# A change to a kernel

A Trainium2 kernel in raw Bass. Each change is traced through the code before it is run; then its result is given, and at the end why.

## The inputs

From the reference program:

~~~python
kernel_name = 'mk_decoder_postln_d1_seqx_r8_54f964'
~~~

The reference program's inputs, by name, type and shape:

~~~text
x: float32 [8, 128, 512]
ctx_4096: float32 [8, 128, 512]
L0_attn_w_qkv: float32 [512, 6144]
L0_attn_w_o: float32 [4096, 512]
L0_xattn_Wq: float32 [512, 4096]
L0_xattn_Wk: float32 [512, 1024]
L0_xattn_Wv: float32 [512, 1024]
L0_xattn_Wo: float32 [4096, 512]
L0_xattn_q_norm_w: float32 [128]
L0_xattn_k_norm_w: float32 [128]
L0_ffn_w1q: float32 [1376, 128]
L0_ffn_a1: float32 [2, 512]
L0_ffn_b1: float32 [1376, 2]
L0_ffn_w3q: float32 [1376, 128]
L0_ffn_a3: float32 [2, 512]
L0_ffn_b3: float32 [1376, 2]
L0_ffn_w2q: float32 [512, 344]
L0_ffn_a2: float32 [2, 1376]
L0_ffn_b2: float32 [512, 2]
~~~

## The kernel

This version passes the check below. Parts that the changes do not touch are left out, as marked.

~~~python
from contextlib import ExitStack
import numpy as np
import concourse.bass as bass
from concourse import mybir
F32 = mybir.dt.float32
F32R = mybir.dt.float32r
ACT = mybir.ActivationFunctionType
ALU = mybir.AluOpType
AX = mybir.AxisListType
P = 128
B = 8
S = 128
D = 512
NC = D // P
HD = 128
G = 8
HPG = 4
STEPS = G * B
TOK = B * S
HALF = TOK // 2
SCALE = float(HD) ** -0.5
RMS_EPS = 1e-6
LN_EPS = 1e-5
FF = 1376
QF = FF // 4
# ... lines 26 to 31 stand in the diff
def need(eng, sem, count):
    if isinstance(count, int) and count <= 0:
        return
    eng.wait_ge(sem, count)
def live(g, b, shift):
    return not isinstance(g, int) or 0 <= B * g + b + shift < STEPS
def build(nc, t):
    with ExitStack() as top:
        def alloc(scope, name, shape, dt=F32):
            return scope.enter_context(nc.sbuf_tensor(name, shape, dt))
        def sem(name):
            return top.enter_context(nc.semaphore(name))
        acc = alloc(top, "acc", [P, B, D])
        ident = alloc(top, "ident", [P, P])
# ... lines 46 to 55 left out
        ps = top.enter_context(nc.psum_tensor("ps", [P, 8, 512], F32))
        attn = ExitStack()
        xH = alloc(attn, "xH", [P, NC, TOK], F32R)
        xL = alloc(attn, "xL", [P, NC, TOK], F32R)
        cH = alloc(attn, "cH", [P, NC, TOK], F32R)
        cL = alloc(attn, "cL", [P, NC, TOK], F32R)
        QH = alloc(attn, "QH", [P, 2, HPG, HALF], F32R)
        QL = alloc(attn, "QL", [P, 2, HPG, HALF], F32R)
        KHL = alloc(attn, "KHL", [P, 2, 2, 2 * S], F32R)
        VH = alloc(attn, "VH", [P, 4, 2, HD], F32R)
        VL = alloc(attn, "VL", [P, 4, 2, HD], F32R)
        wqH = alloc(attn, "wqH", [P, HPG, NC, HD], F32R)
        wqL = alloc(attn, "wqL", [P, HPG, NC, HD], F32R)
        wkH = alloc(attn, "wkH", [P, NC, 2 * HD], F32R)
        wkL = alloc(attn, "wkL", [P, NC, 2 * HD], F32R)
        woH = alloc(attn, "woH", [P, HPG, D], F32R)
        woL = alloc(attn, "woL", [P, HPG, D], F32R)
        rawq = alloc(attn, "rawq", [P, 2, NC, HD])
        rawko = alloc(attn, "rawko", [P, HPG * D])
        pr = alloc(attn, "pr", [P, HPG, 2 * S])
        PH = alloc(attn, "PH", [P, 2, HPG * S], F32R)
        PL = alloc(attn, "PL", [P, 2, HPG * S], F32R)
        OH = alloc(attn, "OH", [P, 2, HPG * S], F32R)
# ... lines 79 to 92 left out
        sq = alloc(only2, "sq", [P, HALF])
        junk = alloc(only2, "junk", [P, 2, HD])
        kss = alloc(only2, "kss", [P, 2, 2])
        kms = alloc(only2, "kms", [P, 2])
        krs = alloc(only2, "krs", [P, 2])
        qms = alloc(only2, "qms", [P, HPG])
# ... lines 99 to 124 stand in the diff
        def pair(name):
            return [sem(f"{name}{a}") for a in range(2)]
        q_done, kv_done, kt_done, sc_done = pair("q_done"), pair("kv_done"), pair("kt_done"), pair("sc_done")
        pt_done, pv_done, o_done = pair("pt_done"), pair("pv_done"), pair("o_done")
        sq_done = sem("sq_done")
        act_kv, act_k, act_p, act_exp, act_q, act_o = (pair(n) for n in (
            "act_kv", "act_k", "act_p", "act_exp", "act_q", "act_o"))
        dve_v, dve_k, dve_max, dve_p, dve_rs, dve_q, dve_o, dve_y = (pair(n) for n in (
            "dve_v", "dve_k", "dve_max", "dve_p", "dve_rs", "dve_q", "dve_o", "dve_y"))
        dve_bias, dve_add, dve_nm, dve_qms = sem("dve_bias"), sem("dve_add"), sem("dve_nm"), sem("dve_qms")
        pool_p = pair("pool_p")
        pool_kms, pool_krs, pool_k, pool_q = sem("pool_kms"), sem("pool_krs"), sem("pool_k"), sem("pool_q")
        in_q = [sem(f"in_q{i}") for i in range(2)]
        in_kv, in_o, in_bias = sem("in_kv"), sem("in_o"), sem("in_bias")
        in_x = [sem(f"in_x{i}") for i in range(2 * NC)]
        in_acc, in_w = sem("in_acc"), sem("in_w")
        in_c = [sem(f"in_c{i}") for i in range(2)]
        act_wq, act_wkv, act_wo = sem("act_wq"), sem("act_wkv"), sem("act_wo")
        pool_wq, pool_wo, dve_wkv, dve_wo = sem("pool_wq"), sem("pool_wo"), sem("dve_wkv"), sem("dve_wo")
        act_x, dve_x, act_c, pool_c = sem("act_x"), sem("dve_x"), sem("act_c"), sem("pool_c")
        z_id, id_ok, half_ok, ones_ok, qkw_ok = sem("z_id"), sem("id_ok"), sem("half_ok"), sem("ones_ok"), sem("qkw_ok")
# ... lines 146 to 154 stand in the diff
        lora2_done, ff_tt2H, ff_tt2L = sem("lora2_done"), sem("ff_tt2H"), sem("ff_tt2L")
        ff_hsH, ff_hsL, down_done, ff_y = sem("ff_hsH"), sem("ff_hsL"), sem("down_done"), sem("ff_y")
        l3_bn, l3_mv, l3_ve, l3_rs, l3_ok, out_ok = (sem(n) for n in ("l3_bn", "l3_mv", "l3_ve", "l3_rs", "l3_ok", "out_ok"))
        def steps(eng, a, step, last):
            for s in range(-4, B):
                step(a, s // B, s % B)
            with eng.Fori(1, G - 1) as g:
                for b in range(B):
# ... lines 163 to 168 stand in the diff
        @block.sync
        def _(sp):
            def load_q(w, m, first=False):
                if not first:
                    need(sp, pool_wq, HPG * w + m - 1)
                sp.dma_start(rawq[:, m % 2], t["wq"][w, m]).then_inc(in_q[m % 2], 16)
# ... lines 175 to 185 left out
            for i in range(2 * NC):
                n, c = i // NC, i % NC
                cols = slice(n * HALF, (n + 1) * HALF)
# ... lines 189 to 212 left out
            def load_context(j):
                need(sp, pool_c, j - 1)
                sp.dma_start(rawc[:, j % 2], t["cT"][j // 2][:, (j % 2) * HALF:(j % 2 + 1) * HALF]).then_inc(in_c[j % 2], 16)
            load_context(0)
            load_context(1)
            group(0, G - 1, G - 1, True)
            for j in range(2, 2 * NC):
                load_context(j)
# ... lines 221 to 239 stand in the diff
            sp.wait_ge(out_ok, 16 * B)
        @block.tensor
        def _(pe):
            def parts(lH, lL, rH, rL):
                return ((lH, rH), (lH, rL), (lL, rH))
            def project_q(a, g, b):
                gq, half, m = q_block(g, b)
                n = B * g + b + 4
                s = B * g + b
# ... lines 249 to 256 stand in the diff
                    need(pe, dve_lnt, B)
# ... lines 258 to 264 stand in the diff
                need(pe, dve_qms, n)
                for i in range(HPG):
                    mm = pe.matmul(ps[:, B_T, i:i + 1], sq[:, i * S:(i + 1) * S], ones[:, :], start=i == 0,
                                   stop=i == HPG - 1, skip_group_check=True)
                mm.then_inc(sq_done, 1)
            def project_kv(a, g, b):
                s2 = B * g + b + 2
                bb_ = (b + 2) % B
                if bb_ == 0:
                    need(pe, dve_wkv, g + (b + 2) // B + G * a + 1)
                need(pe, dve_v[a], s2)
                if a == 0 and isinstance(g, int) and s2 == 0:
                    pe.wait_ge(dve_x, NC)
                if a == 1 and isinstance(g, int) and s2 == 0:
                    need(pe, pool_c, 2 * NC)
                    need(pe, dve_lnt, B)
                tiles = ((xH, xL),) if a == 0 else ((cH, cL), (xH, xL))
                for j, (sH, sL) in enumerate(tiles):
                    for c in range(NC):
                        tok = slice(bb_ * S, (bb_ + 1) * S)
                        for i, (l, r) in enumerate(parts(sH[:, c, tok], sL[:, c, tok], wkH[:, c, :], wkL[:, c, :])):
                            mm = pe.matmul(ps[:, B_P1, j * 2 * HD:(j + 1) * 2 * HD], l, r,
                                           start=c == 0 and i == 0, stop=c == NC - 1 and i == 2)
                mm.then_inc(kv_done[a], 1)
            def turn_keys(a, g, b):
                s1 = B * g + b + 1
                par = (b + 1) % 2
                if a == 0:
# ... lines 293 to 299 stand in the diff
                mm.then_inc(kt_done[a], 1)
            def scores(a, g, b):
                s = B * g + b
                half, tok = b // 4, slice((b % 4) * S, (b % 4 + 1) * S)
# ... lines 304 to 308 left out
                for h in range(HPG):
                    out = ps[:, B_S + h // 2, h % 2 * 256:h % 2 * 256 + 256]
                    if a == 0:
                        pe.matmul(out, QH[:, half, h, tok], KHL[:, b % 2, :, 0:n], start=True, stop=False,
                                  skip_group_check=True)
                        mm = pe.matmul(out[:, 0:n], QL[:, half, h, tok], KHL[:, b % 2, 0, 0:n], start=False, stop=True,
                                       skip_group_check=True)
# ... lines 316 to 329 left out
            def weigh_values(a, g, b):
# ... lines 331 to 335 left out
                for j in range(a + 1):
                    for i, (l, r) in enumerate(parts(VH[:, v, j], VL[:, v, j], PH[:, j, :], PL[:, j, :])):
                        mm = pe.matmul(ps[:, B_O, :], l, r, start=j == 0 and i == 0, stop=j == a and i == 2)
                mm.then_inc(pv_done[a], 1)
            def project_out(a, g, b):
# ... lines 341 to 344 left out
                for h in range(HPG):
# ... lines 346 to 348 left out
                    for i, (l, r) in enumerate(parts(OH[:, par, tok], OL[:, par, tok], woH[:, h], woL[:, h])):
                        mm = pe.matmul(ps[:, B_Y, :], l, r, start=h == 0 and i == 0, stop=h == HPG - 1 and i == 2)
                mm.then_inc(o_done[a], 1)
            def turn_norm(b):
                need(pe, ln_ok[0], b + 1)
                need(pe, dve_k[0], min(b + STEPS - 4 + 1, STEPS))
                need(pe, dve_q[0], STEPS)
                need(pe, dve_lnt, b)
# ... lines 357 to 369 stand in the diff
                if last and live(g, b, -2):
                    project_out(a, g, b)
                if live(g, b, -1):
# ... lines 373 to 375 left out
                if a == 1 and live(g, b, 4):
                    first = isinstance(g, int) and g < 0
                    if not first:
# ... lines 379 to 389 stand in the diff
            pe.wait_ge(id_ok, 1)
# ... lines 391 to 423 stand in the diff
                    cols = slice(k * P, k * P + rows)
                    tok = slice(n * HALF, (n + 1) * HALF)
                    need(pe, ff_mid, u - 1)
                    for i in range(2):
                        out = ps[0:rows, 2 * (u % 2) + i, :]
                        for j, (l, r) in enumerate(parts(wgH[:, i, cols], wgL[:, i, cols], xsH[:, tok], xsL[:, tok])):
# ... lines 430 to 438 stand in the diff
                tok = slice(b * S, (b + 1) * S)
                if b % 4 == 0:
                    need(pe, ff_hsL, 3 * (b // 4 + 1))
                    need(pe, ff_tt2L, b // 4 + 1)
                need(pe, ff_y, b - 1)
                for k in range(3):
                    rows = KT[k]
# ... lines 446 to 450 left out
        def _(act):
            def high(out, src, scale=1.0):
                return act.activation(out, src, ACT.Copy, scale=scale)
            def split_wq(w, m):
                need(act, in_q[m % 2], 16 * (2 * w + m // 2 + 1))
                high(wqH[:, m], rawq[:, m % 2]).then_inc(act_wq, 1)
            def split_wkv(w):
                need(act, in_kv, 16 * (w + 1))
                high(wkH[:, :, :], rawko[:, 0:NC * 2 * HD].rearrange("p (c n) -> p c n", c=NC)).then_inc(act_wkv, 1)
            def split_wo(w):
# ... lines 461 to 466 stand in the diff
                if live(g, b, 1):
                    need(act, kv_done[a], s + 2)
                    kv = ps[:, B_P1, 0:(a + 1) * 2 * HD].rearrange("p (j n) -> p j n", n=2 * HD)
                    v, par = (b + 1) % 4, (b + 1) % 2
                    high(VH[:, v, 0:a + 1], kv[:, :, HD:2 * HD])
                    if a == 0:
                        act.activation(kraw[:, par, 0:1], kv[:, :, 0:HD], ACT.Copy).then_inc(act_kv[0], 1)
# ... lines 474 to 488 left out
                if live(g, b, 0):
                    need(act, dve_max[a], s + 1)
                    half = b // 4
                    for h in range(HPG):
# ... lines 493 to 495 left out
                        else:
                            x = act.activation(pr[:, h, :], ps[:, B_S + h // 2, (h % 2) * 256:(h % 2 + 1) * 256], ACT.Exp,
                                               bias=nbias[:, h:h + 1], scale=qsc[:, half, h, b % 4:b % 4 + 1],
                                               accum_out=sums[:, h:h + 1])
                    x.then_inc(act_exp[a], 1)
# ... lines 501 to 510 stand in the diff
                    need(act, lnt_done, c + 1)
                    high(xH[:, :, c * S:(c + 1) * S], ps[:, B_P0, :].rearrange("p (c n) -> p c n", c=NC)).then_inc(act_lnt, 1)
                if live(g, b, -1):
# ... lines 514 to 519 stand in the diff
                if b == 6 and refill:
                    need(act, kv_done[a], s + 2)
                    split_wkv(w + 1)
                if live(g, b, 1):
                    need(act, kt_done[a], s + 2)
                    n, par = S * (a + 1), (b + 1) % 2
                    high(KHL[:, par, 0, 0:n], ps[:, B_P0, 0:n], 1.0 if a == 0 else qkw[:, 0:1]).then_inc(act_k[a], 1)
# ... lines 527 to 530 left out
            def split_x(n):
                for c in range(NC):
                    cols = slice(n * HALF, (n + 1) * HALF)
                    act.wait_ge(in_x[n * NC + c], 16)
                    high(xH[:, c, cols], xraw[:, c, cols]).then_inc(act_x, 1)
# ... lines 536 to 538 left out
            split_x(1)
            split_wq(0, 2)
            split_wq(0, 3)
# ... lines 542 to 562 stand in the diff
                    rows = KT[k % 3]
# ... lines 564 to 581 stand in the diff
                return dve.tensor_tensor(out, src, f32(hi), ALU.subtract)
            def split_wkv(w):
                need(dve, act_wkv, w + 1)
                low(wkL[:, :, :], rawko[:, 0:NC * 2 * HD].rearrange("p (c n) -> p c n", c=NC), wkH[:, :, :]).then_inc(dve_wkv, 1)
            def norm_stats(a, b):
                dve.bn_stats(bn6[:, b, :], acc[:, b, :]).then_inc(ln_bn[a], 1)
                need(dve, ln_bn[a], b + 1)
                dve.bn_aggr(mv[:, b, :], bn6[:, b, :]).then_inc(ln_mv[a], 1)
                need(dve, ln_mv[a], b + 1)
                dve.tensor_scalar(ve[:, b:b + 1], mv[:, b, 1:2], LN_EPS, None, ALU.add).then_inc(ln_ve[a], 1)
            def norm_apply(a, b):
# ... lines 593 to 598 stand in the diff
                if live(g, b, 1):
                    need(dve, act_kv[a], s + 2)
                    kv = ps[:, B_P1, 0:(a + 1) * 2 * HD].rearrange("p (j n) -> p j n", n=2 * HD)
                    v = (b + 1) % 4
                    low(VL[:, v, 0:a + 1], kv[:, :, HD:2 * HD], VH[:, v, 0:a + 1]).then_inc(dve_v[a], 1)
                if live(g, b, 0):
# ... lines 605 to 617 left out
                    else:
# ... lines 619 to 624 left out
                        dve.tensor_tensor(nbias[:, :], nmax[:, :], qsc[:, b // 4, :, b % 4], ALU.mult).then_inc(dve_max[1], 1)
                if live(g, b, -1):
                    need(dve, act_p[a], s)
                    for j in range(a + 1):
                        x = low(PL[:, j], ps[:, B_T + j, :], PH[:, j])
# ... lines 630 to 635 stand in the diff
                        low(woL[:, h], rawko[:, h * D:(h + 1) * D], woH[:, h]).then_inc(dve_wo, 1)
                if live(g, b, 0):
                    need(dve, act_exp[a], s + 1)
                    need(dve, pool_p[a], s)
                    dve.reciprocal(rsum[:, :], sums[:, :]).then_inc(dve_rs[a], 1)
                if live(g, b, 4):
# ... lines 642 to 651 stand in the diff
                    low(xL[:, :, c * S:(c + 1) * S], ps[:, B_P0, :].rearrange("p (c n) -> p c n", c=NC),
                        xH[:, :, c * S:(c + 1) * S]).then_inc(dve_lnt, 1)
# ... lines 654 to 664 stand in the diff
                if isinstance(g, int) and s - 2 >= STEPS - B and live(g, b, -2):
                    need(dve, dve_y[a], s - 1)
                    norm_stats(a, s - 2 - (STEPS - B))
                if a == 1 and live(g, b, 4):
                    need(dve, sq_done, s + 5)
                    need(dve, pool_q, s + 4)
                    dve.tensor_scalar(qms[:, :], ps[:, B_T, 0:HPG], HD * RMS_EPS, None, ALU.add).then_inc(dve_qms, 1)
                if live(g, b, 1):
                    need(dve, act_k[a], s + 2)
                    n, par = S * (a + 1), (b + 1) % 2
                    if a == 0:
                        low(KHL[:, par, 1, 0:n], ps[:, B_P0, 0:n], KHL[:, par, 0, 0:n]).then_inc(dve_k[0], 1)
                    else:
                        dve.scalar_tensor_tensor(out=KHL[:, par, 1, 0:n], in0=ps[:, B_P0, 0:n], scalar=qkw[:, 0:1],
                                                 in1=f32(KHL[:, par, 0, 0:n]), op0=ALU.mult, op1=ALU.subtract).then_inc(dve_k[1], 1)
            def split_x(n):
                for c in range(NC):
                    cols = slice(n * HALF, (n + 1) * HALF)
                    need(dve, act_x, n * NC + c + 1)
                    low(xL[:, c, cols], xraw[:, c, cols], xH[:, c, cols]).then_inc(dve_x, 1)
# ... lines 685 to 742 stand in the diff
                    dve.tensor_tensor(acc[:, b, :], ps[:, 6 + b % 2, :], acc[:, b, :], ALU.add).then_inc(ff_y, 1)
                    need(dve, ff_y, b + 1)
                    dve.bn_stats(bn6[:, b, :], acc[:, b, :]).then_inc(l3_bn, 1)
# ... lines 746 to 748 left out
                    dve.tensor_scalar(ve[:, b:b + 1], mv[:, b, 1:2], LN_EPS, None, ALU.add).then_inc(l3_ve, 1)
# ... lines 750 to 755 left out
        def _(pool):
            def low(out, src, hi):
                return pool.tensor_tensor(out, src, f32(hi), ALU.subtract)
# ... lines 759 to 761 left out
            def step(a, g, b):
# ... lines 763 to 792 left out
                if a == 1 and live(g, b, 4):
                    _, half, m = q_block(g, b)
# ... lines 795 to 808 left out
            for m in range(HPG):
                split_wq(0, m)
# ... lines 811 to 819 stand in the diff
                    rows = KT[k % 3]
                    need(pool, ff_mid, u + 1)
                    src = mid[0:rows, u % 3]
                    out = hs[0:rows, k % 3]
                    if k < 3:
                        if n == 1:
                            need(pool, ff_hsL, k + 1)
                        pool.tensor_copy(out, src).then_inc(ff_hs, 1)
# ... lines 828 to 833 left out
def kernel(x, ctx_4096, L0_attn_w_qkv, L0_attn_w_o, L0_xattn_Wq, L0_xattn_Wk, L0_xattn_Wv, L0_xattn_Wo,
# ... lines 835 to 838 left out
    def arr(v):
        return np.asarray(v)
# ... lines 841 to 853 left out
    def hidden_tiles(w):
        out = np.zeros(w.shape[:-1] + (NT, P), w.dtype)
        for k in range(NT):
# ... lines 857 to 878 stand in the diff
    t = {n: nc.dram_tensor(f"in_{n}", v.shape, F32, kind="ExternalInput").ap() for n, v in data.items()}
    t["out"] = nc.dram_tensor("out", (B, S, D), F32, kind="ExternalOutput").ap()
# ... lines 881 to 883 left out
~~~

## The check

Each version is built for the chip and then run in the instruction-level simulator with its race detector on. The run must end, and the outputs must be finite and agree with the reference within bounds. A version can fail by a data race, a semaphore race, a deadlock, NaN or inf, wrong values, a read of memory that it has not written, or a refusal by the build. The simulator fills memory that was never written with NaN and refuses most reads of bytes that still belong to an earlier tile. The race detector takes semaphore waits and drains, with what follows from them, as order. Queue order serves between TensorE's matmuls and transposes, except in the row-tile case below; on another engine it does not order a compute instruction's write after an earlier compute instruction's read, whatever the distance. It also counts as data races, when nothing orders them, two engines on one PSUM bank and 32-partition quadrant, reads included; two matmuls from different row tiles of one tiling mode into one bank and quadrant; and two Pool instructions in which different Q7 cores both read or both write the same 16 partitions, the cores being counted from each operand's start partition. A wait on an engine's compute instruction covers its earlier compute instructions. Most reads of SBUF or PSUM bytes last written under another tensor's name are refused, padding included.

## Change 1, to the kernel above

~~~diff
--- before.py
+++ after.py
@@ -26,6 +26,10 @@
 KT = [128, 128, QF - 256]
 NT = 4 * len(KT)
 LORA = 0.5
+FF_STEPS = {STEPS: (0, 1, 2, 3), STEPS + 1: (4, 5)}
+FF_XS = {STEPS - 2: (0, 1), STEPS - 1: (2, 3), STEPS: (4, 5), STEPS + 1: (6,), STEPS + 2: (7,)}
+FF_TURN = {1: 6, 3: 7}
+FF_LORA = 6
 B_S, B_T, B_O, B_Y, B_P0, B_P1 = 0, 2, 4, 5, 6, 7
 def f32(ap):
     return ap.bitcast(F32)
@@ -99,26 +103,30 @@
         qsc = alloc(only2, "qsc", [P, 2, HPG, HPG])
         only2.close()
         attn.close()
-        x2T = alloc(top, "x2T", [P, NC, TOK])
-        xs = alloc(top, "xs", [P, B, P])
-        xsH = alloc(top, "xsH", [P, TOK], F32R)
-        xsL = alloc(top, "xsL", [P, TOK], F32R)
         wraw = alloc(top, "wraw", [P, 2, NT * P])
         wgH = alloc(top, "wgH", [P, 2, NT * P], F32R)
         wgL = alloc(top, "wgL", [P, 2, NT * P], F32R)
-        braw = alloc(top, "braw", [P, 2, NT * P])
-        bb = alloc(top, "bb", [P, 2, NT * P], F32R)
-        apad = alloc(top, "apad", [P, NC, P])
         w2raw = alloc(top, "w2raw", [P, 3, D])
         w2H = alloc(top, "w2H", [P, 3, D], F32R)
         w2L = alloc(top, "w2L", [P, 3, D], F32R)
-        a2pad = alloc(top, "a2pad", [P, NT, P])
+        apad = alloc(top, "apad", [P, NC, P])
+        xs = alloc(top, "xs", [P, B, P])
+        tt = alloc(top, "tt", [P, TOK], F32R)
+        x2T = alloc(top, "x2T", [P, NC, TOK])
+        xsH = alloc(top, "xsH", [P, TOK], F32R)
+        xsL = alloc(top, "xsL", [P, TOK], F32R)
+        tt2 = alloc(top, "tt2", [P, TOK], F32R)
         b2raw = alloc(top, "b2raw", [P, D])
         bb2 = alloc(top, "bb2", [P, D], F32R)
-        tt = alloc(top, "tt", [P, TOK], F32R)
-        tt2 = alloc(top, "tt2", [P, TOK], F32R)
+        braw = alloc(top, "braw", [P, 2, NT * P])
+        bb = alloc(top, "bb", [P, 2, NT * P], F32R)
+        a2raw = alloc(top, "a2raw", [P, NT, P])
+        a2A = alloc(top, "a2A", [P, NT, P], F32R)
+        a2B = alloc(top, "a2B", [P, NT, P], F32R)
         gate = alloc(top, "gate", [P, 2, HALF])
         mid = alloc(top, "mid", [P, 3, HALF])
+        midH = alloc(top, "midH", [P, 2, HALF], F32R)
+        midL = alloc(top, "midL", [P, 2, HALF], F32R)
         hs = alloc(top, "hs", [P, 3, HALF])
         hsH = alloc(top, "hsH", [P, 3, TOK], F32R)
         hsL = alloc(top, "hsL", [P, 3, TOK], F32R)
@@ -146,9 +154,9 @@
         ln_bn, ln_mv, ln_ve, ln_rs, ln_ok = pair("ln_bn"), pair("ln_mv"), pair("ln_ve"), pair("ln_rs"), pair("ln_ok")
         lnt_done, act_lnt, dve_lnt = sem("lnt_done"), sem("act_lnt"), sem("dve_lnt")
         in_ff = [sem(f"in_ff{i}") for i in range(7)]
-        zero_b = sem("zero_b")
         ff_xs, ff_t_done, ff_x2T, ff_xsH, ff_xsL = sem("ff_xs"), sem("ff_t_done"), sem("ff_x2T"), sem("ff_xsH"), sem("ff_xsL")
         ff_wH, ff_wL, ff_w2H, ff_w2L = sem("ff_wH"), sem("ff_wL"), sem("ff_w2H"), sem("ff_w2L")
+        zero_a2, ff_a2H, ff_a2L, ff_midH, ff_midL = (sem(n) for n in ("zero_a2", "ff_a2H", "ff_a2L", "ff_midH", "ff_midL"))
         ff_bH, ff_bL, ff_b2H, ff_b2L = sem("ff_bH"), sem("ff_bL"), sem("ff_b2H"), sem("ff_b2L")
         lora_done, ff_ttH, ff_ttL = sem("lora_done"), sem("ff_ttH"), sem("ff_ttL")
         up_done, ff_gate, ff_mid, ff_hs = sem("up_done"), sem("ff_gate"), sem("ff_mid"), sem("ff_hs")
@@ -163,6 +171,10 @@
                     step(a, g, b)
             for s in range(STEPS - B, last):
                 step(a, s // B, s % B)
+        def q_bank(g, b):
+            return (B_P0, B_Y, B_O, B_S)[b - 4] if isinstance(g, int) and g < 0 else B_P0
+        def turn_banks(b):
+            return (B_P0, B_P1) if b % 2 == 0 or b == 7 else (B_S, B_S + 1)
         def q_block(g, b):
             return g + (b + 4) // B, (b + 4) // 4 % 2, b % 4
         block = top.enter_context(nc.Block())
@@ -221,19 +233,18 @@
             with sp.Fori(G, 2 * G - 1) as w:
                 group(1, w, w, True)
             group(1, 2 * G - 1, G - 1, False)
-            need(sp, o_done[1], STEPS)
-            need(sp, dve_y[1], STEPS)
-            need(sp, zero_b, 1)
+            need(sp, kv_done[1], STEPS)
             for i in range(2):
                 sp.dma_start(wraw[:, i], t["w13"][i]).then_inc(in_ff[i], 16)
+            for i in range(2):
+                sp.dma_start(braw[:, i], t["b13"][i]).then_inc(in_ff[3], 16)
             sp.dma_start(apad[:, :, :], t["apad"]).then_inc(in_ff[2], 16)
-            for q in range(4):
-                for i in range(2):
-                    sp.dma_start(braw[32 * q + 2 * i:32 * q + 2 * i + 2, i, :], t["b13"][i]).then_inc(in_ff[3], 16)
-                sp.dma_start(b2raw[32 * q:32 * q + 2, :], t["b2T"]).then_inc(in_ff[4], 16)
-            sp.dma_start(a2pad[:, :, :], t["a2pad"]).then_inc(in_ff[5], 16)
             for k in range(3):
                 sp.dma_start(w2raw[0:KT[k], k, :], t["w2T"][128 * k:128 * k + KT[k], :]).then_inc(in_ff[6], 16)
+            need(sp, sc_done[1], STEPS)
+            sp.dma_start(b2raw[:, :], t["b2T"]).then_inc(in_ff[4], 16)
+            need(sp, o_done[1], STEPS)
+            sp.dma_start(a2raw[:, :, :], t["a2pad"]).then_inc(in_ff[5], 16)
             for b in range(B):
                 need(sp, l3_ok, b + 1)
                 sp.dma_start(t["out"][b], acc[:, b, :]).then_inc(out_ok, 16)
@@ -249,8 +260,8 @@
                 if half == 0:
                     need(pe, pool_wq, HPG * (gq + G * a) + m + 1)
                 need(pe, dve_k[a], s + 1)
-                if isinstance(g, int) and s < 0:
-                    need(pe, dve_q[a], n)
+                if isinstance(g, int) and n == 4:
+                    need(pe, dve_q[a], 4)
                 if a == 0 and isinstance(g, int) and n in (0, 4):
                     pe.wait_ge(dve_x, NC * (1 + half))
                 if a == 1 and isinstance(g, int) and n in (0, 4):
@@ -258,7 +269,7 @@
                 for c in range(NC):
                     for i, (l, r) in enumerate(parts(wqH[:, m, c], wqL[:, m, c], xH[:, c, half * HALF:(half + 1) * HALF],
                                                      xL[:, c, half * HALF:(half + 1) * HALF])):
-                        mm = pe.matmul(ps[:, B_P0, :], l, r, start=c == 0 and i == 0, stop=c == NC - 1 and i == 2)
+                        mm = pe.matmul(ps[:, q_bank(g, b), :], l, r, start=c == 0 and i == 0, stop=c == NC - 1 and i == 2)
                 mm.then_inc(q_done[a], 1)
             def square_sums(n):
                 need(pe, act_q[1], n + 1)
@@ -293,7 +304,10 @@
                     need(pe, act_kv[0], s1 + 1)
                 else:
                     need(pe, pool_k, s1 + 1)
-                need(pe, dve_q[a], B * g + b + 5 if live(g, b, 4) else STEPS)
+                if isinstance(g, int) and g < 0:
+                    need(pe, dve_q[a], 1)
+                else:
+                    need(pe, dve_q[a], B * g + b + 5 if live(g, b, 4) else STEPS)
                 for j in range(a + 1):
                     src = kraw[:, par, 0] if a == 0 else kn[:, j]
                     mm = pe.transpose(ps[:, B_P0, j * S:(j + 1) * S], src, ident[:, :])
@@ -357,13 +371,39 @@
                 for c in range(NC):
                     mm = pe.transpose(ps[:, B_P0, c * P:(c + 1) * P], acc[:, b, c * P:(c + 1) * P], ident[:, :])
                 mm.then_inc(lnt_done, 1)
+            def turn_x2(b):
+                need(pe, ff_xs, b + 1)
+                if b == 0:
+                    need(pe, dve_k[1], STEPS)
+                    need(pe, dve_v[1], STEPS)
+                    need(pe, act_exp[1], STEPS)
+                need(pe, ff_xsL, b - 1 if b < 7 else b)
+                one, two = turn_banks(b)
+                for c in range(NC):
+                    pe.transpose(ps[:, one, c * P:(c + 1) * P], acc[:, b, c * P:(c + 1) * P], ident[:, :])
+                pe.transpose(ps[:, two, 0:P], xs[:, b, :], ident[:, :]).then_inc(ff_t_done, 1)
+            def lora_in(n):
+                pe.wait_ge(in_ff[2], 16)
+                need(pe, ff_x2T, B // 2 * (n + 1))
+                need(pe, dve_o[1] if n == 0 else dve_y[1], STEPS)
+                for c in range(NC):
+                    mm = pe.matmul(ps[:, B_O + n, :], apad[:, c, :], x2T[:, c, n * HALF:(n + 1) * HALF],
+                                   start=c == 0, stop=c == NC - 1)
+                mm.then_inc(lora_done, 1)
             def step(a, g, b):
+                static = isinstance(g, int)
+                s = B * g + b
                 if live(g, b, 0):
                     scores(a, g, b)
                 if live(g, b, -1):
                     turn_probs(a, g, b)
+                if static and s == -2:
+                    project_kv(a, g, b)
                 if live(g, b, 4):
                     project_q(a, g, b)
+                if a == 1 and static:
+                    for c in FF_STEPS.get(s, ()):
+                        turn_x2(c)
                 if a == 0 and isinstance(g, int) and B * g + b >= STEPS - 4:
                     turn_norm(B * g + b - (STEPS - 4))
                 last = isinstance(g, int) and B * g + b >= STEPS - 4
@@ -379,11 +419,13 @@
                         square_sums(B * g + b + 4)
                     elif b > 4:
                         square_sums(b - 5)
+                if static and s == -1:
+                    project_kv(a, g, b)
                 if live(g, b, 1):
                     if a == 0 and isinstance(g, int) and STEPS - 4 <= B * g + b:
                         need(pe, dve_lnt, B * g + b - (STEPS - 4) + 1)
                     turn_keys(a, g, b)
-                if live(g, b, 2):
+                if live(g, b, 2) and not (static and s < 0):
                     project_kv(a, g, b)
                 if a == 1 and isinstance(g, int) and (g, b) == (-1, B - 1):
                     square_sums(3)
@@ -391,33 +433,25 @@
             pe.wait_ge(ones_ok, 1)
             steps(pe, 0, step, STEPS + 4)
             steps(pe, 1, step, STEPS + 2)
-            for b in range(B):
-                need(pe, ln_ok[1], b + 1)
-                need(pe, ff_xs, b + 1)
-                need(pe, ff_x2T, 2 * (b - 1))
-                need(pe, ff_xsL, b - 1)
-                for c in range(NC):
-                    pe.transpose(ps[:, b % 2, c * P:(c + 1) * P], acc[:, b, c * P:(c + 1) * P], ident[:, :])
-                pe.transpose(ps[:, 2 + b % 2, 0:P], xs[:, b, :], ident[:, :]).then_inc(ff_t_done, 1)
-            pe.wait_ge(in_ff[2], 16)
-            for n in range(2):
-                need(pe, ff_x2T, 8 + 8 * n)
-                for c in range(NC):
-                    mm = pe.matmul(ps[:, 4 + n, :], apad[:, c, :], x2T[:, c, n * HALF:(n + 1) * HALF],
-                                   start=c == 0, stop=c == NC - 1)
-                mm.then_inc(lora_done, 1)
-            pe.wait_ge(in_ff[5], 16)
+            lora_in(0)
             pe.wait_ge(ff_wL, 2)
             pe.wait_ge(ff_bL, 2)
-            pe.wait_ge(ff_xsL, B)
-            def lora2(n, k):
+            def lora2(u):
+                n, k = u // NT, u % NT
                 rows = KT[k % 3]
-                need(pe, ff_mid, n * NT + k + 1)
-                mm = pe.matmul(ps[:, 4 + n, :], a2pad[0:rows, k, :], mid[0:rows, (n * NT + k) % 3, :],
-                               start=k == 0, stop=k == NT - 1)
-                mm.then_inc(lora2_done, 1)
+                need(pe, ff_midL, u + 1)
+                if u == 0:
+                    pe.wait_ge(ff_a2L, 1)
+                for i, (l, r) in enumerate(((a2A, midH), (a2B, midL))):
+                    x = pe.matmul(ps[:, B_O + n, :], l[0:rows, k, :], r[0:rows, u % 2, :],
+                                  start=k == 0 and i == 0, stop=False, skip_group_check=True)
+                if k < NT - 1:
+                    x.then_inc(lora2_done, 1)
+                else:
+                    x.then_inc(lora2_done, 1)
             for n in range(2):
                 need(pe, ff_ttL, n + 1)
+                need(pe, ff_xsL, B // 2 * (n + 1))
                 for k in range(NT):
                     u = n * NT + k
                     rows = KT[k % 3]
@@ -430,9 +464,14 @@
                             pe.matmul(out, l, r, start=j == 0, stop=False)
                         mm = pe.matmul(out, bb[:, i, cols], tt[:, tok], start=False, stop=True)
                     mm.then_inc(up_done, 1)
-                    if k >= 1:
-                        lora2(n, k - 1)
-                lora2(n, NT - 1)
+                    if u >= 2:
+                        lora2(u - 2)
+                    if u in FF_TURN:
+                        turn_x2(FF_TURN[u])
+                    if u == FF_LORA:
+                        lora_in(1)
+            lora2(2 * NT - 2)
+            lora2(2 * NT - 1)
             pe.wait_ge(ff_w2L, 1)
             pe.wait_ge(ff_b2L, 1)
             for b in range(B):
@@ -461,6 +500,12 @@
                 need(act, in_o, 16 * (w + 1))
                 for h in range(HPG):
                     high(woH[:, h], rawko[:, h * D:(h + 1) * D]).then_inc(act_wo, 1)
+            def take_x2(b):
+                one, two = turn_banks(b)
+                need(act, ff_t_done, b + 1)
+                act.activation(x2T[:, :, b * S:(b + 1) * S], ps[:, one, :].rearrange("p (c n) -> p c n", c=NC),
+                               ACT.Copy).then_inc(ff_x2T, 1)
+                high(xsH[:, b * S:(b + 1) * S], ps[:, two, 0:P]).then_inc(ff_xsH, 1)
             def step(a, g, b):
                 s = B * g + b
                 w = g + G * a
@@ -501,10 +546,10 @@
                 if live(g, b, 4):
                     _, half, m = q_block(g, b)
                     need(act, q_done[a], s + 5)
-                    x = high(QH[:, half, m], ps[:, B_P0, :], SCALE if a == 0 else 1.0)
+                    x = high(QH[:, half, m], ps[:, q_bank(g, b), :], SCALE if a == 0 else 1.0)
                     if a == 1:
                         need(act, sq_done, s + 4)
-                        x = act.activation(sq[:, :], ps[:, B_P0, :], ACT.Square)
+                        x = act.activation(sq[:, :], ps[:, q_bank(g, b), :], ACT.Square)
                     x.then_inc(act_q[a], 1)
                 if a == 0 and isinstance(g, int) and s >= STEPS - 4:
                     c = s - (STEPS - 4)
@@ -514,6 +559,17 @@
                     need(act, pv_done[a], s)
                     need(act, o_done[a], s - 2)
                     high(OH[:, (b - 1) % 2], ps[:, B_O, :]).then_inc(act_o[a], 1)
+                if a == 1 and isinstance(g, int):
+                    for c in FF_STEPS.get(s, ()):
+                        take_x2(c)
+                    if s in (STEPS - 1, STEPS):
+                        i = s - (STEPS - 1)
+                        act.wait_ge(in_ff[i], 16)
+                        high(wgH[:, i], wraw[:, i]).then_inc(ff_wH, 1)
+                    if s == STEPS:
+                        act.wait_ge(in_ff[3], 16 * 2)
+                        for i in range(2):
+                            high(bb[:, i], braw[:, i]).then_inc(ff_bH, 1)
                 refill = not isinstance(g, int) or (0 <= g < G and w + 1 < 2 * G)
                 if b < 4 and refill:
                     split_wq(w + 1, b)
@@ -542,21 +598,22 @@
             steps(act, 0, step, STEPS + 4)
             act.wait_ge(qkw_ok, 1)
             steps(act, 1, step, STEPS + 2)
-            for i in range(2):
-                act.wait_ge(in_ff[i], 16)
-                high(wgH[:, i], wraw[:, i]).then_inc(ff_wH, 1)
-            for b in range(B):
-                need(act, ff_t_done, b + 1)
-                act.activation(x2T[:, :, b * S:(b + 1) * S], ps[:, b % 2, :].rearrange("p (c n) -> p c n", c=NC),
-                               ACT.Copy).then_inc(ff_x2T, 2)
-                high(xsH[:, b * S:(b + 1) * S], ps[:, 2 + b % 2, 0:P]).then_inc(ff_xsH, 1)
-                if b == 2:
-                    act.wait_ge(in_ff[3], 16 * 8)
-                    for i in range(2):
-                        high(bb[:, i], braw[:, i]).then_inc(ff_bH, 1)
-            for n in range(2):
+            def lora_high(n):
                 need(act, lora_done, n + 1)
-                high(tt[:, n * HALF:(n + 1) * HALF], ps[:, 4 + n, :], LORA).then_inc(ff_ttH, 1)
+                high(tt[:, n * HALF:(n + 1) * HALF], ps[:, B_O + n, :], LORA).then_inc(ff_ttH, 1)
+            def split_mid(u):
+                rows = KT[u % NT % 3]
+                need(act, ff_mid, u + 1)
+                need(act, lora2_done, u - 1)
+                high(midH[0:rows, u % 2], mid[0:rows, u % 3]).then_inc(ff_midH, 1)
+            def finish(n):
+                cols = slice(n * HALF, (n + 1) * HALF)
+                for k in range(3):
+                    need(act, ff_hs, n * NT + 9 + k + 1)
+                    high(hsH[0:KT[k], k, cols], hs[0:KT[k], k, :]).then_inc(ff_hsH, 1)
+                need(act, lora2_done, NT * (n + 1))
+                high(tt2[:, cols], ps[:, B_O + n, :], LORA).then_inc(ff_tt2H, 1)
+            lora_high(0)
             for n in range(2):
                 for k in range(NT):
                     u = n * NT + k
@@ -564,18 +621,31 @@
                     need(act, up_done, u + 1)
                     need(act, ff_mid, u - 1)
                     act.activation(gate[0:rows, u % 2], ps[0:rows, 2 * (u % 2), :], ACT.Silu).then_inc(ff_gate, 1)
-                need(act, lora2_done, NT * (n + 1))
-                high(tt2[:, n * HALF:(n + 1) * HALF], ps[:, 4 + n, :], LORA).then_inc(ff_tt2H, 1)
-                for k in range(3):
-                    need(act, ff_hs, n * NT + 9 + k + 1)
-                    high(hsH[0:KT[k], k, n * HALF:(n + 1) * HALF], hs[0:KT[k], k, :]).then_inc(ff_hsH, 1)
-                if n == 0:
-                    act.wait_ge(in_ff[6], 16 * 3)
-                    for k in range(3):
-                        x = high(w2H[0:KT[k], k], w2raw[0:KT[k], k])
-                    x.then_inc(ff_w2H, 1)
-                    act.wait_ge(in_ff[4], 16 * 4)
-                    high(bb2[:, :], b2raw[:, :]).then_inc(ff_b2H, 1)
+                    if u == 0:
+                        act.wait_ge(in_ff[5], 16)
+                        act.wait_ge(zero_a2, 1)
+                        high(a2A[:, :, :], a2raw[:, :, :])
+                        wide = [v[:, :, :].rearrange("p k (q c) -> p k q c", q=4) for v in (a2B, a2raw)]
+                        for q in range(4):
+                            x = high(wide[0][:, :, q, 0:2], wide[1][:, :, q, 0:2])
+                        x.then_inc(ff_a2H, 1)
+                    if u >= 1:
+                        split_mid(u - 1)
+                    if u in FF_TURN:
+                        take_x2(FF_TURN[u])
+                    if u == FF_LORA:
+                        lora_high(1)
+                    if u == 8:
+                        act.wait_ge(in_ff[6], 16 * 3)
+                        for j in range(3):
+                            x = high(w2H[0:KT[j], j], w2raw[0:KT[j], j])
+                        x.then_inc(ff_w2H, 1)
+                        act.wait_ge(in_ff[4], 16)
+                        high(bb2[:, :], b2raw[:, :]).then_inc(ff_b2H, 1)
+                    if u == NT + 2:
+                        finish(0)
+            split_mid(2 * NT - 1)
+            finish(1)
         @block.vector
         def _(dve):
             def low(out, src, hi):
@@ -593,6 +663,9 @@
                 need(dve, ln_rs[a], b + 1)
                 dve.tensor_scalar(acc[:, b, :], acc[:, b, :], mv[:, b, 0:1], rstd[:, b:b + 1],
                                   ALU.subtract, ALU.mult).then_inc(ln_ok[a], 1)
+            def take_xs(b):
+                need(dve, ff_xsH, b + 1)
+                low(xsL[:, b * S:(b + 1) * S], ps[:, turn_banks(b)[1], 0:P], xsH[:, b * S:(b + 1) * S]).then_inc(ff_xsL, 1)
             def step(a, g, b):
                 s = B * g + b
                 w = g + G * a
@@ -630,6 +703,11 @@
                     x.then_inc(dve_p[a], 1)
                 if isinstance(g, int) and s - 3 >= STEPS - B and live(g, b, -3):
                     norm_apply(a, s - 3 - (STEPS - B))
+                if a == 1 and isinstance(g, int):
+                    for c in FF_XS.get(s, ()):
+                        need(dve, ln_ok[1], c + 1)
+                        dve.tensor_reduce(xs[:, c, :], acc[:, c, :].rearrange("p (c f) -> p f c", c=NC), AX.X,
+                                          ALU.add).then_inc(ff_xs, 1)
                 if b == 2 and live(g, b, -2):
                     for h in range(2):
                         need(dve, act_wo, HPG * w + h + 1)
@@ -642,10 +720,10 @@
                     _, half, m = q_block(g, b)
                     need(dve, act_q[a], s + 5)
                     if a == 0:
-                        dve.scalar_tensor_tensor(out=QL[:, half, m], in0=ps[:, B_P0, :], scalar=SCALE, in1=f32(QH[:, half, m]),
+                        dve.scalar_tensor_tensor(out=QL[:, half, m], in0=ps[:, q_bank(g, b), :], scalar=SCALE, in1=f32(QH[:, half, m]),
                                                  op0=ALU.mult, op1=ALU.subtract).then_inc(dve_q[0], 1)
                     else:
-                        low(QL[:, half, m], ps[:, B_P0, :], QH[:, half, m]).then_inc(dve_q[1], 1)
+                        low(QL[:, half, m], ps[:, q_bank(g, b), :], QH[:, half, m]).then_inc(dve_q[1], 1)
                 if a == 0 and isinstance(g, int) and s >= STEPS - 4:
                     c = s - (STEPS - 4)
                     need(dve, act_lnt, c + 1)
@@ -654,11 +732,27 @@
                 if live(g, b, -1):
                     need(dve, act_o[a], s)
                     low(OL[:, (b - 1) % 2], ps[:, B_O, :], OH[:, (b - 1) % 2]).then_inc(dve_o[a], 1)
+                if a == 1 and isinstance(g, int):
+                    for c in FF_STEPS.get(s, ()):
+                        take_xs(c)
+                    if s in (STEPS - 1, STEPS):
+                        i = s - (STEPS - 1)
+                        need(dve, ff_wH, i + 1)
+                        low(wgL[:, i], wraw[:, i], wgH[:, i]).then_inc(ff_wL, 1)
+                    if s == STEPS:
+                        for i in range(2):
+                            need(dve, ff_bH, i + 1)
+                            for q in (1, 3):
+                                r = slice(32 * q, 32 * q + 32)
+                                x = low(bb[r, i], braw[r, i], bb[r, i])
+                            x.then_inc(ff_bL, 1)
                 refill = not isinstance(g, int) or (0 <= g < G and w + 1 < 2 * G)
                 if b == 6 and refill:
                     split_wkv(w + 1)
                 if live(g, b, -2):
                     bb_ = (b - 2) % B
+                    if a == 0 and isinstance(g, int) and s == 2:
+                        dve.wait_ge(in_acc, 16)
                     need(dve, o_done[a], s - 1)
                     need(dve, dve_y[a], s - 2)
                     dve.tensor_tensor(acc[:, bb_, :], ps[:, B_Y, :], acc[:, bb_, :], ALU.add).then_inc(dve_y[a], 1)
@@ -685,58 +779,62 @@
             split_x(0)
             split_wkv(0)
             split_x(1)
-            dve.wait_ge(in_acc, 16)
             steps(dve, 0, step, STEPS + 4)
             dve.wait_ge(in_w, 32)
             dve.tensor_tensor(qkw[:, :], qw[:, :], kw[:, :], ALU.mult).then_inc(qkw_ok, 1)
             dve.wait_ge(qkw_ok, 1)
             steps(dve, 1, step, STEPS + 3)
-            for b in range(B):
-                need(dve, ln_ok[1], b + 1)
-                dve.tensor_reduce(xs[:, b, :], acc[:, b, :].rearrange("p (c f) -> p f c", c=NC), AX.X, ALU.add).then_inc(ff_xs, 1)
-            for i in range(2):
-                need(dve, ff_wH, i + 1)
-                low(wgL[:, i], wraw[:, i], wgH[:, i]).then_inc(ff_wL, 1)
-            for b in range(B):
-                need(dve, ff_xsH, b + 1)
-                low(xsL[:, b * S:(b + 1) * S], ps[:, 2 + b % 2, 0:P], xsH[:, b * S:(b + 1) * S]).then_inc(ff_xsL, 1)
-            for i in range(2):
-                need(dve, ff_bH, i + 1)
-                for q in (1, 3):
-                    r = slice(32 * q, 32 * q + 32)
-                    x = low(bb[r, i], braw[r, i], bb[r, i])
-                x.then_inc(ff_bL, 1)
-            for n in range(2):
-                need(dve, ff_ttH, n + 1)
+            def lora_low(n, out, hi_done, lo_done):
+                need(dve, hi_done, n + 1)
                 cols = slice(n * HALF, (n + 1) * HALF)
-                dve.scalar_tensor_tensor(out=tt[64:128, cols], in0=ps[64:128, 4 + n, :], scalar=LORA, in1=f32(tt[64:128, cols]),
-                                         op0=ALU.mult, op1=ALU.subtract).then_inc(ff_ttL, 1)
+                dve.scalar_tensor_tensor(out=out[64:128, cols], in0=ps[64:128, B_O + n, :], scalar=LORA,
+                                         in1=f32(out[64:128, cols]), op0=ALU.mult, op1=ALU.subtract).then_inc(lo_done, 1)
+            def split_mid(u):
+                rows = KT[u % NT % 3]
+                need(dve, ff_midH, u + 1)
+                low(midL[0:rows, u % 2], mid[0:rows, u % 3], midH[0:rows, u % 2]).then_inc(ff_midL, 1)
+            def finish(n):
+                cols = slice(n * HALF, (n + 1) * HALF)
+                for k in range(3):
+                    need(dve, ff_hsH, n * 3 + k + 1)
+                    low(hsL[0:KT[k], k, cols], hs[0:KT[k], k, :], hsH[0:KT[k], k, cols]).then_inc(ff_hsL, 1)
+                lora_low(n, tt2, ff_tt2H, ff_tt2L)
+            lora_low(0, tt, ff_ttH, ff_ttL)
             for n in range(2):
                 for k in range(NT):
                     u = n * NT + k
                     rows = KT[k % 3]
                     need(dve, ff_gate, u + 1)
-                    need(dve, lora2_done, u - 2)
                     need(dve, ff_hs, u - 2)
+                    need(dve, ff_midL, u - 2)
                     dve.tensor_tensor(mid[0:rows, u % 3], ps[0:rows, 2 * (u % 2) + 1, :], gate[0:rows, u % 2],
                                       ALU.mult).then_inc(ff_mid, 1)
-                for k in range(3):
-                    need(dve, ff_hsH, n * 3 + k + 1)
-                    cols = slice(n * HALF, (n + 1) * HALF)
-                    low(hsL[0:KT[k], k, cols], hs[0:KT[k], k, :], hsH[0:KT[k], k, cols]).then_inc(ff_hsL, 1)
-                need(dve, ff_tt2H, n + 1)
-                dve.scalar_tensor_tensor(out=tt2[64:128, cols], in0=ps[64:128, 4 + n, :], scalar=LORA,
-                                         in1=f32(tt2[64:128, cols]), op0=ALU.mult, op1=ALU.subtract).then_inc(ff_tt2L, 1)
-                if n == 0:
-                    need(dve, ff_w2H, 1)
-                    for k in range(3):
-                        x = low(w2L[0:KT[k], k], w2raw[0:KT[k], k], w2H[0:KT[k], k])
-                    x.then_inc(ff_w2L, 1)
-                    need(dve, ff_b2H, 1)
-                    for q in (1, 3):
-                        r = slice(32 * q, 32 * q + 32)
-                        x = low(bb2[r, :], b2raw[r, :], bb2[r, :])
-                    x.then_inc(ff_b2L, 1)
+                    if u == 0:
+                        need(dve, ff_a2H, 1)
+                        wide = [v[:, :, :].rearrange("p k (q c) -> p k q c", q=4) for v in (a2A, a2raw)]
+                        for q in range(4):
+                            x = low(wide[0][:, :, q, 2:4], wide[1][:, :, q, 2:4], wide[0][:, :, q, 2:4])
+                        x.then_inc(ff_a2L, 1)
+                    if u >= 1:
+                        split_mid(u - 1)
+                    if u in FF_TURN:
+                        take_xs(FF_TURN[u])
+                    if u == FF_LORA:
+                        lora_low(1, tt, ff_ttH, ff_ttL)
+                    if u == 8:
+                        need(dve, ff_w2H, 1)
+                        for j in range(3):
+                            x = low(w2L[0:KT[j], j], w2raw[0:KT[j], j], w2H[0:KT[j], j])
+                        x.then_inc(ff_w2L, 1)
+                        need(dve, ff_b2H, 1)
+                        for q in (1, 3):
+                            r = slice(32 * q, 32 * q + 32)
+                            x = low(bb2[r, :], b2raw[r, :], bb2[r, :])
+                        x.then_inc(ff_b2L, 1)
+                    if u == NT + 2:
+                        finish(0)
+            split_mid(2 * NT - 1)
+            finish(1)
             for b in range(B + 1):
                 if b < B:
                     need(dve, down_done, b + 1)
@@ -811,9 +909,7 @@
             steps(pool, 0, step, STEPS + 4)
             steps(pool, 1, step, STEPS + 2)
             pool.wait_ge(o_done[1], STEPS)
-            pool.wait_ge(dve_y[1], STEPS)
-            pool.memset(braw[:, :, :], 0.0)
-            pool.memset(b2raw[:, :], 0.0).then_inc(zero_b, 1)
+            pool.memset(a2B[:, :, :], 0.0).then_inc(zero_a2, 1)
             for n in range(2):
                 for k in range(NT):
                     u = n * NT + k
@@ -857,22 +953,27 @@
             at = k // 3 * QF + k % 3 * P
             out[..., k, :KT[k % 3]] = w[..., at:at + KT[k % 3]]
         return out
+    def rows(w, i):
+        out = np.zeros((4, 32, w.shape[1]), w.dtype)
+        out[:, 2 * i:2 * i + 2] = w
+        return out.reshape(P, -1)
     def copies(*factors):
         out = np.zeros((factors[0].shape[1], 4, 32), factors[0].dtype)
         for i, f in enumerate(factors):
             out[:, :, 2 * i:2 * i + 2] = f.T[:, None, :]
         return out.reshape(-1, P)
     w13 = np.stack([hidden_tiles(arr(w).T).reshape(P, NT * P) for w in (L0_ffn_w1q, L0_ffn_w3q)])
-    b13 = np.stack([hidden_tiles(arr(w).T).reshape(2, NT * P) for w in (L0_ffn_b1, L0_ffn_b3)])
+    b13 = np.stack([rows(hidden_tiles(arr(w).T).reshape(2, NT * P), i) for i, w in enumerate((L0_ffn_b1, L0_ffn_b3))])
+    b2T = rows(arr(L0_ffn_b2).T, 0) + rows(arr(L0_ffn_b2).T, 1)
     apad = copies(arr(L0_ffn_a1), arr(L0_ffn_a3)).reshape(NC, P, P).transpose(1, 0, 2)
-    a2pad = hidden_tiles(copies(arr(L0_ffn_a2)).T).transpose(2, 1, 0)
+    a2pad = hidden_tiles(copies(arr(L0_ffn_a2), arr(L0_ffn_a2)).T).transpose(2, 1, 0)
     data = {
         "xT": arr(x).reshape(TOK, D).T.reshape(NC, P, TOK), "x": arr(x).transpose(1, 0, 2),
         "cT": arr(ctx_4096).reshape(TOK, D).T.reshape(NC, P, TOK),
         "wq": wq, "wkv": wkv, "wo": wo, "bias": bias,
         "qw": arr(L0_xattn_q_norm_w).reshape(P, 1), "kw": arr(L0_xattn_k_norm_w).reshape(P, 1),
         "w13": w13, "b13": b13, "apad": apad, "a2pad": a2pad,
-        "w2T": arr(L0_ffn_w2q).T, "b2T": arr(L0_ffn_b2).T,
+        "w2T": arr(L0_ffn_w2q).T, "b2T": b2T,
     }
     data = {n: np.ascontiguousarray(v) for n, v in data.items()}
     nc = bacc.Bacc("TRN2", target_bir_lowering=False, num_devices=1)
~~~

### Trace

1. Hunks, in order.
- Constants: `FF_STEPS`, `FF_XS`, `FF_TURN`, `FF_LORA`.
- Allocations after `attn.close()`: new order, `a2pad` replaced by `a2raw/a2A/a2B`, `midH/midL` added.
- Semaphores: `zero_b` goes; `zero_a2`, `ff_a2H/L`, `ff_midH/L` come.
- `q_bank` and `turn_banks` choose PSUM banks.
- Sync: FF loads wait `kv_done[1]`, then `sc_done[1]`, then `o_done[1]`.
- PE: first four Q projections use banks 6, 5, 4, 0; early `project_kv` moves; `turn_x2` and `lora_in` are interleaved; `lora2` becomes two split matmuls.
- ACT and DVE: x2/xs work, weight splits and `finish(n)` move into the steps; the `in_acc` wait moves to s == 2.
- Pool: memset of `a2B` only.
- Host: `b13`, `b2T`, `a2pad` are padded.

2. Layout of the attention scope, in bytes from its base. xH 0–16384, xL –32768, cH –49152, cL –65536, QH –81920, QL –98304, KHL (2·2·256·4 = 4096) –102400, VH (4·2·128·4 = 4096) –106496, VL –110592, wqH –118784, wqL –126976, wkH –131072, wkL –135168, woH –143360, woL –151552, rawq –155648, rawko –163840.

3. Layout of the FF tensors, which start at the same base because `only2.close()` and `attn.close()` free everything above it. NT·P = 1536.
- wraw 0–12288, wgH –24576, wgL –36864, w2raw –43008, w2H –49152, w2L –55296.
- apad –57344, xs –61440, tt –65536, x2T –81920, xsH –86016, xsL –90112, tt2 –94208.
- b2raw –96256, bb2 –98304, braw –110592, bb –122880.
- a2raw –129024, a2A –135168, a2B –141312, gate –145408, mid –151552, midH –155648, midL –159744.
- hs –165888, hsH –178176, hsL –190464.

x2T covers QH exactly, and braw covers KHL, VH and VL exactly.

4. Space. 190464 + acc 16384 + ident 512 = 207360. The Trainium skill gives about 208 KiB usable, so about 5,500 bytes remain for the small top-level tensors of the left-out lines. Visible names there (`bn6` 192 bytes, `mv` 64, `ve`, `rstd`, `ones`) are small. No refusal follows from the printed lines.

5. Is each early load safe after `need(sp, kv_done[1], STEPS)`? The last `project_kv` has s2 = 63 and is issued at s = 61. The last `project_q` (n = 63) is issued at s = 59, before it on PE. Thus xH, xL, cH and cL have no later reader. wraw, w2raw and apad lie wholly within them. Closed for those three.

6. b2raw lies in QL. `need(sp, sc_done[1], STEPS)` precedes it, and scores are the readers of QL. a2raw lies in wqL and wkH, both dead by then. Closed.

7. Does braw have that cover? The line is `sp.dma_start(braw[:, i], t["b13"][i]).then_inc(in_ff[3], 16)`, issued before the `sc_done` wait, so it follows only `kv_done[1] >= 64`.
- braw[:, 0] is 98304–104448: all of KHL and the first half of VH.
- braw[:, 1] is 104448–110592: the rest of VH and all of VL.

At s = 62, ACT executes `need(act, kv_done[a], s + 2)`, that is 64, and then `high(VH[:, v, 0:a + 1], ...)` with v = 63 % 4 = 3. This write begins on the very increment that releases the DMA. Slot 3 of VH spans 105472–106496, inside braw[:, 1].

8. Is there a path from those accesses to the DMA? The SP queue issues wraw twice and braw twice with no further wait. After kv_done = 64 come DVE's `low(VL[:, v, ...])`, ACT's and DVE's writes of `KHL[:, 1]` for key 63, the scores of s = 62 and 63 that read KHL, and `weigh_values` that reads VH and VL. None of them is covered by a value of `kv_done[1]`. The 64th increment comes from `project_kv` on PE, and it covers only earlier PE work and what PE had waited for. PE's `need(pe, dve_v[a], s2)` covers V splits up to 62 values, or 63 at s2 = 63, never the 64th.

9. Could the layout spare it? Only a gap or reordering between the two scopes would, and both lists print from their first tensor. The boundaries coincide at 81920, 98304 and 110592. The separate `sc_done` wait for b2raw also fits this layout, since QL is read by scores. The overlap stands for a stack allocation.

10. Other accesses. x2T over QH: ACT's first `take_x2(0)` at s = 64 waits for `ff_t_done`, whose transpose PE issues after the scores of 63. xs over cL: DVE's first reduction at s = 62 is past the last matmuls on cL, since DVE at s = 62 has waited for `act_kv` 64. bb over wqH and wqL is written at s = 64. These close.

11. Q banks in the prologue: n = 0..3 use banks 6, 5, 4, 0. For a = 1 the O, Y and S banks of pass 0 are drained, because `turn_norm(7)` waits `ln_ok[0]` 8, which follows all of `dve_y[0]`. At n = 4, `need(pe, dve_k[a], s + 1)` frees bank 6. `turn_keys(-1)` needs `dve_q` 1, from n = 0. For `project_kv` at s = -1, `dve_v` 1 is produced by DVE's step -1 from kv_done 1. No cycle appears.

12. The split of `a2raw`: `a2B` columns 0:2 of each quadrant come from ACT after `zero_a2`, and columns 2:4 of `a2A` are replaced by the low part. This gives A = [high, low] against midH and B = [high, 0] against midL, the three products wanted. The memset of a2B over woH follows `o_done[1]` 64. The mid slot is guarded by `ff_midL` and `ff_hs` at u - 2. Closed.

13. Weighing. The braw DMA writes over KHL, VH and VL while the last key/value splits write them and the last matmuls read them, and no semaphore orders the pairs on any schedule. Should the detector not speak first, a matmul reading VH or KHL would meet bytes last written as braw, which is category G, or use wrong values. The unordered DMA write comes first in rank, so the forecast is a data race.

Verdict before the run: it fails with a data race (chance of passing: 5 in 100).

### Result

The version was refused by the build.

~~~text
AssertionError: memset: ap has dtype dt.float32r, which MEMSET cannot write (the compiler back end fails NEFF generation with NCC_IXCG864, an ISA check); memset a float32 bitcast of the access pattern instead, ap.bitcast(dt.float32), which fills it with the constant's float32 bits (a float32r matmul truncates the low 12 mantissa bits of whatever the tile holds)
  line 982, in kernel: build(nc, t)
  line 853, in build: @block.gpsimd
  line 912, in _: pool.memset(a2B[:, :, :], 0.0).then_inc(zero_a2, 1)
~~~

## Trying a fix

The message refuses `pool.memset(a2B[:, :, :], 0.0)`, line 912: `a2B` was allocated by the change as `F32R`, and MEMSET cannot write that type. A repair can fill the same bytes through `f32`. Two later faults need mending too. Step 7's early `braw` load overlaps KHL, VH and VL; `pv_done[1]` at 64 covers their last readers, while `o_done[1]` would likely close a cycle through `ff_bH`. At s = 64, `turn_x2(2)` waits for `ff_xsL` 1. Its `take_x2(0)` stands behind ACT's wait for `pv_done[1]` 64, and that likely comes from `weigh_values` in left-out lines 373 to 375, after `turn_x2`. The patch therefore puts the transposes after that call.

~~~diff
--- before.py
+++ after.py
@@ -237,6 +237,4 @@
             for i in range(2):
                 sp.dma_start(wraw[:, i], t["w13"][i]).then_inc(in_ff[i], 16)
-            for i in range(2):
-                sp.dma_start(braw[:, i], t["b13"][i]).then_inc(in_ff[3], 16)
             sp.dma_start(apad[:, :, :], t["apad"]).then_inc(in_ff[2], 16)
             for k in range(3):
@@ -244,4 +242,7 @@
             need(sp, sc_done[1], STEPS)
             sp.dma_start(b2raw[:, :], t["b2T"]).then_inc(in_ff[4], 16)
+            need(sp, pv_done[1], STEPS)
+            for i in range(2):
+                sp.dma_start(braw[:, i], t["b13"][i]).then_inc(in_ff[3], 16)
             need(sp, o_done[1], STEPS)
             sp.dma_start(a2raw[:, :, :], t["a2pad"]).then_inc(in_ff[5], 16)
@@ -402,7 +403,4 @@
                 if live(g, b, 4):
                     project_q(a, g, b)
-                if a == 1 and static:
-                    for c in FF_STEPS.get(s, ()):
-                        turn_x2(c)
                 if a == 0 and isinstance(g, int) and B * g + b >= STEPS - 4:
                     turn_norm(B * g + b - (STEPS - 4))
@@ -420,4 +418,7 @@
                     elif b > 4:
                         square_sums(b - 5)
+                if a == 1 and static:
+                    for c in FF_STEPS.get(s, ()):
+                        turn_x2(c)
                 if static and s == -1:
                     project_kv(a, g, b)
@@ -910,5 +911,5 @@
             steps(pool, 1, step, STEPS + 2)
             pool.wait_ge(o_done[1], STEPS)
-            pool.memset(a2B[:, :, :], 0.0).then_inc(zero_a2, 1)
+            pool.memset(f32(a2B[:, :, :]), 0.0).then_inc(zero_a2, 1)
             for n in range(2):
                 for k in range(NT):
~~~

The float32 view closes the refusal. `braw` now follows the last reads of KHL, VH and VL, and ACT's wait for it at s = 64 needs only PE work placed ahead of the transposes. `turn_x2` keeps its order and waits, so its counts hold. The remaining risk lies in left-out lines and in what the refusal hid: the Q banks of the prologue and `lora2` with `stop=False`. A pass is somewhat more likely than not. Chance of passing: 62 in 100.

The patched version passed the check.

The pass confirms that the three repairs together satisfy the check; the patched version was not run on a chip. The float32 view cures the refusal. No run tested the other two moves alone, so "Two later faults need mending too" claims more than is proven: the wait cycles rest on a guess at left-out lines. The patch gives up the earliest `braw` load and the transposes' place ahead of `project_out`. Other early loads remain.

## Why change 1 failed

A builder may refuse an operand for its dtype whatever the semaphores around it do. The deciding rule comes from the message, which cites an ISA check.

The version before the change also cleared buffers on Pool, with `pool.memset(braw[:, :, :], 0.0)` and `pool.memset(b2raw[:, :], 0.0)`. Both were allocated without a dtype argument, so they took the default `F32`, and that protected them. The change clears a matmul operand instead.

The bits of 0.0 are all zero, so the truncation by a float32r matmul alters nothing.

On a chip. The build refuses this version, so no program exists and nothing reaches a chip.

The trace in hindsight. Step 12 went wrong. It took up "The memset of a2B over woH follows `o_done[1]` 64" and closed on order alone. It never asked whether MEMSET can write a float32r access pattern, although the allocation prints `F32R`, the memset has no `f32(...)`, and both removed memsets had an `F32` target. Step 4 judged the build on space only, so its "No refusal follows from the printed lines" is false.

Step 1 also misplaces some work, without bearing on the result: `finish(0)` and the `w2raw` and `b2raw` splits run inside the FF loop, at `u == NT + 2` and `u == 8`, and `finish(1)` runs after that loop, none of them in the attention steps.

The race of steps 7 to 9 was never run, because the build stopped first. Recounted, its offsets hold: KHL, VH and VL fill 98304–110592, exactly the span of `braw`, and the DMA waits only for `kv_done[1]`. The race is therefore likely on the printed code, but it ranks below a refusal, so the forecast of step 13 is false. In the patched version the load waits for `pv_done[1]` as well.

Step 11 looked for a cycle in the prologue only. The cycle that the try names at s = 64 depends on where `weigh_values` is called, which the page does not print, and no run showed it.

To carry over. When a change adds a memset, moves one to another buffer or changes the dtype of a buffer that one fills, read the dtype in that buffer's allocation: MEMSET cannot write a float32r access pattern, and the float32 bitcast that the message names is a cure. Do this before tracing semaphores, since a build refusal precedes any race.
